# Layer 0: the sort and counting of the far-edge keys divided over two turns of the gather pipeline

A Trainium2 kernel in raw Bass, reviewed for correctness before it was run.

## The reference

~~~python
import numpy as np
import jax
import jax.numpy as jnp
def _softmax(x, axis=-1):
    return jax.nn.softmax(x, axis=axis)
def _gelu(x):
    return jax.nn.gelu(x, approximate=True)
def _silu(x):
    return jax.nn.silu(x)
def _sigmoid(x):
    return jax.nn.sigmoid(x)
def _layernorm(x, axis=-1, eps=1e-05):
    m = jnp.mean(x, axis=axis, keepdims=True)
    v = jnp.var(x, axis=axis, keepdims=True)
    return (x - m) / jnp.sqrt(v + eps)
def _scatter_add(tgt, idx, src, axis=0):
    return tgt.at[idx].add(src)
def _segment_sum(src, seg, n):
    return jax.ops.segment_sum(src, seg, n)
kernel_name = 'mk_gnn_resnorm_d4_gnn_r16_93faec'
def setup_inputs(seed: int=0):
    np.random.seed(seed)
    _w = jnp.asarray
    def _rec_inputs():
        import jax
        import jax.numpy as jnp
        _gk = jax.random.key(seed)
        x = -0.0003713 + 1 * jax.random.normal(jax.random.fold_in(_gk, 1), (6250, 128), jnp.float32)
        src = jax.random.randint(jax.random.fold_in(_gk, 2), (100000,), 0, 6250, jnp.int32)
        dst = jax.random.randint(jax.random.fold_in(_gk, 3), (100000,), 0, 6250, jnp.int32)
        _o = jnp.argsort(dst, stable=True)
        src = src[_o]
        dst = dst[_o]
        edge_attr_16 = 0.000254156 + 0.999948 * jax.random.normal(jax.random.fold_in(_gk, 12), (100000, 16), jnp.float32)
        edge_type_8 = jax.random.randint(jax.random.fold_in(_gk, 14), (100000,), 0, 8, jnp.int32)
        edge_weight1 = jax.random.uniform(jax.random.fold_in(_gk, 15), (100000, 1), jnp.float32, 0.0, 1)
        return (x, src, dst, edge_attr_16, edge_type_8, edge_weight1)
    x, src, dst, edge_attr_16, edge_type_8, edge_weight1 = _rec_inputs()
    def _L0_gnn_setup():
        import jax, jax.numpy as jnp
        import numpy as np
        N_NODES = 6250
        N_EDGES = 100000
        D_IN = 128
        D_OUT = 128
        EPS = 1e-12
        key = jax.random.key(seed)
        k1, k2, k3, k4, k5 = jax.random.split(key, 5)
        x = jax.random.normal(k1, (N_NODES, D_IN), dtype=jnp.float32)
        edge_index = jax.random.randint(k2, (2, N_EDGES), 0, N_NODES, dtype=jnp.int64)
        s = 1.0 / np.sqrt(D_IN)
        W_l = jax.random.uniform(k3, (D_IN, D_OUT), jnp.float32, -s, s)
        b_l = jax.random.uniform(k4, (D_OUT,), jnp.float32, -s, s)
        W_r = jax.random.uniform(k5, (D_IN, D_OUT), jnp.float32, -s, s)
        return {'x': x, 'edge_index': edge_index, 'W_l': W_l, 'b_l': b_l, 'W_r': W_r}
    _L0_gnn_all = _L0_gnn_setup()
    _L0_gnn_in = {k: v for k, v in _L0_gnn_all.items() if k in ('W_l', 'b_l', 'W_r')}
    del _L0_gnn_all
    def _L1_gnn_setup():
        import jax, jax.numpy as jnp
        import numpy as np
        N_NODES = 3125
        N_EDGES = 100000
        IN_FEAT = 128
        OUT_FEAT = 128
        NUM_RELS = 8
        key = jax.random.key(seed)
        k1, k2, k3, k4, k5, k6, k7 = jax.random.split(key, 7)
        x = jax.random.normal(k1, (N_NODES, IN_FEAT), dtype=jnp.float32)
        norm = jax.random.uniform(k2, (N_EDGES, 1), dtype=jnp.float32)
        src = jax.random.randint(k3, (N_EDGES,), 0, N_NODES)
        dst = jax.random.randint(k4, (N_EDGES,), 0, N_NODES)
        rel_type = jax.random.randint(k5, (N_EDGES,), 0, NUM_RELS)
        gain = float(np.sqrt(2.0))
        bound = gain * float(np.sqrt(6.0 / (IN_FEAT + OUT_FEAT)))
        weight = jax.random.uniform(k6, (NUM_RELS, IN_FEAT, OUT_FEAT), dtype=jnp.float32, minval=-bound, maxval=bound)
        bias = jax.random.uniform(k7, (OUT_FEAT,), dtype=jnp.float32, minval=-0.1, maxval=0.1)
        return {'x': x, 'norm': norm, 'weight': weight, 'bias': bias, 'src': src, 'dst': dst, 'rel_type': rel_type}
    _L1_gnn_all = _L1_gnn_setup()
    _L1_gnn_in = {k: v for k, v in _L1_gnn_all.items() if k in ('weight', 'bias')}
    del _L1_gnn_all
    def _L2_gnn_setup():
        import jax, jax.numpy as jnp
        import numpy as np
        N = 6250
        E = 100000
        ANN = 128
        HID = 128
        S = ANN + HID
        L = 5
        MLP_H = 256
        OUT = 128
        def _forward(x, edge_index, W, w_ih, w_hh, b_ih, b_hh, l0_w, l0_b, l1_w, l1_b):
            n = x.shape[0]
            s = W.shape[-1]
            src, dst = (edge_index[0], edge_index[1])
            h = jnp.pad(x, ((0, 0), (0, s - x.shape[-1])))
            def step(h, Wl):
                m = h @ Wl
                agg = jax.ops.segment_sum(m[src], dst, num_segments=n)
                gi = agg @ w_ih.T + b_ih
                gh = h @ w_hh.T + b_hh
                ir, iz, in_ = jnp.split(gi, 3, axis=-1)
                hr, hz, hn = jnp.split(gh, 3, axis=-1)
                r = jax.nn.sigmoid(ir + hr)
                z = jax.nn.sigmoid(iz + hz)
                ng = jnp.tanh(in_ + r * hn)
                h_new = (1.0 - z) * ng + z * h
                return (h_new, None)
            h, _ = jax.lax.scan(step, h, W)
            cat = jnp.concatenate([h, x], axis=-1)
            y = jax.nn.relu(cat @ l0_w.T + l0_b)
            y = jax.nn.relu(y @ l1_w.T + l1_b)
            return y
        key = jax.random.key(seed)
        ks = jax.random.split(key, 12)
        sc = 0.05
        return {'x': jax.random.normal(ks[0], (N, ANN), dtype=jnp.float32), 'edge_index': jax.random.randint(ks[1], (2, E), 0, N, dtype=jnp.int64), 'W': jax.random.normal(ks[2], (L, S, S), dtype=jnp.float32) * sc, 'w_ih': jax.random.normal(ks[3], (3 * S, S), dtype=jnp.float32) * sc, 'w_hh': jax.random.normal(ks[4], (3 * S, S), dtype=jnp.float32) * sc, 'b_ih': jax.random.normal(ks[5], (3 * S,), dtype=jnp.float32) * sc, 'b_hh': jax.random.normal(ks[6], (3 * S,), dtype=jnp.float32) * sc, 'l0_w': jax.random.normal(ks[7], (MLP_H, S + ANN), dtype=jnp.float32) * sc, 'l0_b': jax.random.normal(ks[8], (MLP_H,), dtype=jnp.float32) * sc, 'l1_w': jax.random.normal(ks[9], (OUT, MLP_H), dtype=jnp.float32) * sc, 'l1_b': jax.random.normal(ks[10], (OUT,), dtype=jnp.float32) * sc}
    _L2_gnn_all = _L2_gnn_setup()
    _L2_gnn_in = {k: v for k, v in _L2_gnn_all.items() if k in ('W', 'w_ih', 'w_hh', 'b_ih', 'b_hh', 'l0_w', 'l0_b', 'l1_w', 'l1_b')}
    del _L2_gnn_all
    def _L3_gnn_setup():
        import jax, jax.numpy as jnp
        import numpy as np
        N = 3125
        E = 50000
        D = 128
        DE = 16
        key = jax.random.key(seed)
        ks = jax.random.split(key, 12)
        def lin(k, fan_in, fan_out):
            bound = 1.0 / np.sqrt(fan_in)
            kw, kb = jax.random.split(k)
            W = jax.random.uniform(kw, (fan_in, fan_out), jnp.float32, -bound, bound)
            b = jax.random.uniform(kb, (fan_out,), jnp.float32, -bound, bound)
            return (W, b)
        x = jax.random.normal(ks[0], (N, D), jnp.float32)
        edge_index = jax.random.randint(ks[1], (2, E), 0, N, jnp.int64)
        edge_attr = jax.random.normal(ks[2], (E, DE), jnp.float32)
        eW1, eb1 = lin(ks[3], 2 * D + DE, D)
        eW2, eb2 = lin(ks[4], D, D)
        nW1, nb1 = lin(ks[5], 2 * D, D)
        nW2, nb2 = lin(ks[6], D, D)
        return {'x': x, 'edge_index': edge_index, 'edge_attr': edge_attr, 'eW1': eW1, 'eb1': eb1, 'eW2': eW2, 'eb2': eb2, 'nW1': nW1, 'nb1': nb1, 'nW2': nW2, 'nb2': nb2}
    _L3_gnn_all = _L3_gnn_setup()
    _L3_gnn_in = {k: v for k, v in _L3_gnn_all.items() if k in ('eW1', 'eb1', 'eW2', 'eb2', 'nW1', 'nb1', 'nW2', 'nb2')}
    del _L3_gnn_all
    return {'x': x, 'src': src, 'dst': dst, 'edge_attr_16': edge_attr_16, 'edge_type_8': edge_type_8, 'edge_weight1': edge_weight1, 'L0_gnn_W_l': _L0_gnn_in['W_l'], 'L0_gnn_b_l': _L0_gnn_in['b_l'], 'L0_gnn_W_r': _L0_gnn_in['W_r'], 'L1_gnn_weight': _L1_gnn_in['weight'], 'L1_gnn_bias': _L1_gnn_in['bias'], 'L2_gnn_W': _L2_gnn_in['W'], 'L2_gnn_w_ih': _L2_gnn_in['w_ih'], 'L2_gnn_w_hh': _L2_gnn_in['w_hh'], 'L2_gnn_b_ih': _L2_gnn_in['b_ih'], 'L2_gnn_b_hh': _L2_gnn_in['b_hh'], 'L2_gnn_l0_w': _L2_gnn_in['l0_w'], 'L2_gnn_l0_b': _L2_gnn_in['l0_b'], 'L2_gnn_l1_w': _L2_gnn_in['l1_w'], 'L2_gnn_l1_b': _L2_gnn_in['l1_b'], 'L3_gnn_eW1': _L3_gnn_in['eW1'], 'L3_gnn_eb1': _L3_gnn_in['eb1'], 'L3_gnn_eW2': _L3_gnn_in['eW2'], 'L3_gnn_eb2': _L3_gnn_in['eb2'], 'L3_gnn_nW1': _L3_gnn_in['nW1'], 'L3_gnn_nb1': _L3_gnn_in['nb1'], 'L3_gnn_nW2': _L3_gnn_in['nW2'], 'L3_gnn_nb2': _L3_gnn_in['nb2']}
def reference(x, src, dst, edge_attr_16, edge_type_8, edge_weight1, L0_gnn_W_l, L0_gnn_b_l, L0_gnn_W_r, L1_gnn_weight, L1_gnn_bias, L2_gnn_W, L2_gnn_w_ih, L2_gnn_w_hh, L2_gnn_b_ih, L2_gnn_b_hh, L2_gnn_l0_w, L2_gnn_l0_b, L2_gnn_l1_w, L2_gnn_l1_b, L3_gnn_eW1, L3_gnn_eb1, L3_gnn_eW2, L3_gnn_eb2, L3_gnn_nW1, L3_gnn_nb1, L3_gnn_nW2, L3_gnn_nb2):
    import jax
    import jax.numpy as jnp
    def _L0_gnn_ref(x, edge_index, W_l, b_l, W_r):
        import jax, jax.numpy as jnp
        import numpy as np
        N_NODES = 6250
        N_EDGES = 100000
        D_IN = 128
        D_OUT = 128
        EPS = 1e-12
        n = x.shape[0]
        src = edge_index[0]
        dst = edge_index[1]
        msg = x[src]
        summed = jax.ops.segment_sum(msg, dst, num_segments=n)
        cnt = jax.ops.segment_sum(jnp.ones((msg.shape[0],), x.dtype), dst, num_segments=n)
        mean = summed / jnp.maximum(cnt, 1.0)[:, None]
        out = mean @ W_l + b_l + x @ W_r
        norm = jnp.sqrt(jnp.sum(out * out, axis=-1, keepdims=True))
        return out / jnp.maximum(norm, EPS)
    def _L1_gnn_ref(x, norm, weight, bias, src, dst, rel_type):
        import jax, jax.numpy as jnp
        import numpy as np
        N_NODES = 3125
        N_EDGES = 100000
        IN_FEAT = 128
        OUT_FEAT = 128
        NUM_RELS = 8
        n_nodes = x.shape[0]
        hw = jnp.einsum('ni,rio->rno', x, weight)
        msg = hw[rel_type, src] * norm
        h = jax.ops.segment_sum(msg, dst, num_segments=n_nodes)
        h = jax.nn.relu(h + bias)
        return h
    def _L2_gnn_ref(x, edge_index, W, w_ih, w_hh, b_ih, b_hh, l0_w, l0_b, l1_w, l1_b):
        import jax, jax.numpy as jnp
        import numpy as np
        N = 6250
        E = 100000
        ANN = 128
        HID = 128
        S = ANN + HID
        L = 5
        MLP_H = 256
        OUT = 128
        def _forward(x, edge_index, W, w_ih, w_hh, b_ih, b_hh, l0_w, l0_b, l1_w, l1_b):
            n = x.shape[0]
            s = W.shape[-1]
            src, dst = (edge_index[0], edge_index[1])
            h = jnp.pad(x, ((0, 0), (0, s - x.shape[-1])))
            def step(h, Wl):
                m = h @ Wl
                agg = jax.ops.segment_sum(m[src], dst, num_segments=n)
                gi = agg @ w_ih.T + b_ih
                gh = h @ w_hh.T + b_hh
                ir, iz, in_ = jnp.split(gi, 3, axis=-1)
                hr, hz, hn = jnp.split(gh, 3, axis=-1)
                r = jax.nn.sigmoid(ir + hr)
                z = jax.nn.sigmoid(iz + hz)
                ng = jnp.tanh(in_ + r * hn)
                h_new = (1.0 - z) * ng + z * h
                return (h_new, None)
            h, _ = jax.lax.scan(step, h, W)
            cat = jnp.concatenate([h, x], axis=-1)
            y = jax.nn.relu(cat @ l0_w.T + l0_b)
            y = jax.nn.relu(y @ l1_w.T + l1_b)
            return y
        return _forward(x, edge_index, W, w_ih, w_hh, b_ih, b_hh, l0_w, l0_b, l1_w, l1_b)
    def _L3_gnn_ref(x, edge_index, edge_attr, eW1, eb1, eW2, eb2, nW1, nb1, nW2, nb2):
        import jax, jax.numpy as jnp
        import numpy as np
        N = 3125
        E = 50000
        D = 128
        DE = 16
        row, col = (edge_index[0], edge_index[1])
        edge_input = jnp.concatenate([x[row], x[col], edge_attr], axis=-1)
        h = jax.nn.silu(edge_input @ eW1 + eb1)
        m_ij = jax.nn.silu(h @ eW2 + eb2)
        agg = jax.ops.segment_sum(m_ij, row, num_segments=x.shape[0])
        node_input = jnp.concatenate([x, agg], axis=-1)
        update = jax.nn.silu(node_input @ nW1 + nb1) @ nW2 + nb2
        return x + update
    edge_index = jnp.stack([src, dst])
    x = _layernorm(x + _L0_gnn_ref(x, edge_index, L0_gnn_W_l, L0_gnn_b_l, L0_gnn_W_r), axis=-1)
    x = _layernorm(x + _L1_gnn_ref(x, edge_weight1, L1_gnn_weight, L1_gnn_bias, src, dst, edge_type_8), axis=-1)
    x = _layernorm(x + _L2_gnn_ref(x, edge_index, L2_gnn_W, L2_gnn_w_ih, L2_gnn_w_hh, L2_gnn_b_ih, L2_gnn_b_hh, L2_gnn_l0_w, L2_gnn_l0_b, L2_gnn_l1_w, L2_gnn_l1_b), axis=-1)
    x = _layernorm(x + _L3_gnn_ref(x, edge_index, edge_attr_16, L3_gnn_eW1, L3_gnn_eb1, L3_gnn_eW2, L3_gnn_eb2, L3_gnn_nW1, L3_gnn_nb1, L3_gnn_nW2, L3_gnn_nb2), axis=-1)
    return x
_drawn_inputs = setup_inputs
def setup_inputs(seed=0):
    import zlib
    import numpy as np
    out = dict(_drawn_inputs(seed))
    spreads = {}
    factors = {'edge_attr_16': 8.0, 'L2_gnn_l0_b': 3.191, 'L3_gnn_eb1': 8.0, 'L3_gnn_nb1': 8.0}
    for name, (base, spread) in spreads.items():
        noise = np.random.default_rng([zlib.crc32(name.encode()), seed]).standard_normal(out[name].shape)
        drawn = base * np.exp(spread * noise) if base else spread * noise
        out[name] = jnp.asarray(drawn.astype(out[name].dtype))
    for name, factor in factors.items():
        out[name] = (out[name] * factor).astype(out[name].dtype)
    return out
~~~

## The kernel before

This version passed the check below.

Parts that the change does not touch are left out, as marked.

~~~python
import math
from contextlib import ExitStack
import concourse.bass as bass
from concourse import mybir
F32 = mybir.dt.float32
I32 = mybir.dt.int32
ALU = mybir.AluOpType
ACT = mybir.ActivationFunctionType
AX = mybir.AxisListType
D = 128
LANES = 125
TILES = 50
NODES = LANES * TILES
PAIRS = TILES // 2
PAIR = 2 * LANES
EDGES = 100000
RELS = 8
ATTR = 16
SLOT = 128
WIDE = TILES * SLOT
COLS = 784
PART = 98
PARTS = COLS // PART
RANKS_A_TURN = 4
ROWS, ROWS_BLOCKS = 112, 7
TAIL, TOP = 16, 1024
SIXTEENS = COLS // TAIL
LAST_TURN = 19
STAGES = 146
PLACE_AT = 1 << 6
CODE_AT = PLACE_AT * 128
PAD_PLACE = PLACE_AT + 52
PLACE_BIT, NODE_BIT, LANE_BIT = 23, 10, 3
NODE_BITS = (1 << 13) - 1
LOW_BITS = (1 << LANE_BIT) - 1
LATE_PIECES = 7
assert ROWS * ROWS_BLOCKS == COLS
SPARES = SLOT * COLS - EDGES
FULL_LANES, LAST_EDGES = EDGES // COLS, EDGES % COLS
SPLIT = 112
HALF = 4
GROUP = 16
RING = 32
CHUNKS = -(-((EDGES + TILES * (SLOT - 1)) // SLOT) // RING) * RING
TURNS = CHUNKS // RING
BLOCKS = -(-EDGES // (SLOT * HALF)) * HALF
BLOCK_HALVES = BLOCKS // HALF
GATHERED = -(-EDGES // SLOT)
STRIPS = 6
FIRST_STRIP = TILES - STRIPS
NEAR = -(-(EDGES // TILES * FIRST_STRIP) // SLOT)
NEAR_VISITS = -(-(NEAR + TILES - 1) // HALF) * HALF
FAR = COLS - NEAR
ONE_HOT_NONE = 8192.0
STRIP_WIDE = STRIPS * LANES
CELLS = NODES * STRIP_WIDE
CELL_AT = (PLACE_AT + FIRST_STRIP) * LANES
STRIP_PART = STRIPS // 2
SOURCE_PAIRS = TILES // 2
DENSE_HALVES = 2 * SOURCE_PAIRS
NEAR_HALVES = NEAR // HALF
NEED_NEAR = CHUNKS // HALF
assert NEAR % HALF == 0 and NEAR % TAIL == 0 and STRIPS % 2 == 0
RELAY_LAG = 2
TILE_PART, ROW_PART, NEED_PART, FREE_PART = 0, 32, 64, 96
AHEAD = 3
PITCH = CHUNKS + HALF
assert (PITCH - CHUNKS) * SLOT >= SPARES
ONEHOTS = 4
CREDIT = 8
LAG = 3
DEEP = 16
FETCH = 8
LOADED = 8
TILE_COLS = 8
REC1 = 4
REC2 = 2 + ATTR
REC_LATE = REC2 + 1
LATE = 256
LATE_LAYER0, LATE_LAYER1, LATE_ROUND, LATE_LAST = 0, 10, 46, 62
assert LATE_LAYER0 + LATE_LAYER1 + 4 * LATE_ROUND + LATE_LAST == LATE
STATE = 2 * D
GATES = 3 * STATE
LN_EPS = 1e-5
NORM_EPS = 1e-12
class Steps:
    def __init__(self, eng, sem, start=0):
        self.eng, self.sem, self.done = eng, sem, start
# ... lines 89 to 112 left out
def semaphores(nc, c):
# ... lines 114 to 117 left out
    def sem(name):
        made.append(nc.alloc_semaphore(name))
# ... lines 120 to 122 left out
def tables(nc, c):
    def dram(name, shape, dt=F32):
        return nc.dram_tensor(f"{name}_table", shape, dt, kind="Internal").ap()
# ... lines 126 to 191 left out
def down_runs(level):
    now = [x * y for x, y in zip(signs_of_level(level // 2), signs_of_level(level))]
    found = []
    for r in range(TAIL):
        runs, a = [], 0
        while a < SIXTEENS:
            e = a
            while e < SIXTEENS and now[TAIL * e + r] == now[TAIL * a + r]:
                e += 1
            if now[TAIL * a + r] < 0:
                runs.append((a, e))
            a = e
        found.append(runs)
    groups, r = [], 0
    while r < TAIL:
        e = r
        while e < TAIL and found[e] == found[r]:
            e += 1
        runs = found[r]
        while runs:
            n, period = 1, runs[0][1] - runs[0][0]
            if len(runs) > 1:
                low, size, apart = runs[0][0], runs[0][1] - runs[0][0], runs[1][0] - runs[0][0]
                while (n < len(runs) and runs[n] == (low + n * apart, low + n * apart + size)
                       and low + (n + 1) * apart <= SIXTEENS):
                    n += 1
                period = apart if n > 1 else size
            groups.append((r, e, runs[0][0], n, period, runs[0][1] - runs[0][0]))
            runs = runs[n:]
        r = e
    return groups
def sort_edges(nc, K, T, scattered, src, dst, edge_attr, edge_type, edge_weight):
    with ExitStack() as c:
        def sb(name, shape, dt=F32):
            return c.enter_context(nc.sbuf_tensor(name, shape, dt))
        sem = semaphores(nc, c)
        L, C = SLOT, COLS
        FIVE = 5
        SIGNED = 25
        OVER = -(-(1 << 16) // TILES)
        SC_HALF = 8
        NOW = C - LATE
        BANKS = ((0, 4), (4, 7))
# ... lines 235 to 258 left out
        type_f = sb("type_f", [L, C])
        first, end, last = sb("first", [128, TILES]), sb("end", [128, TILES]), sb("last", [128, TILES])
        base = sb("base", [L, TILES])
        less = sb("less", [128, TILES, TILES])
# ... lines 263 to 274 left out
        WIDTH = ROWS_BLOCKS * SLOT
# ... lines 276 to 284 left out
        count_ps = c.enter_context(nc.psum_tensor("count_ps", [128, 2, 256], F32))
        rank = c.enter_context(nc.psum_tensor("rank", [128, 512], F32))[:, 0:FIVE * (PART + 1)]\
            .rearrange("p (n c) -> p n c", n=FIVE)
        tile_row = c.enter_context(nc.psum_tensor("tile_row", [128, SLOT], F32))[:]
        carry = sb("carry", [L, FIVE, PART + 1])
        first_ps = c.enter_context(nc.psum_tensor("first_ps", [128, 512], F32))[:, 0:2 * TILES]
        swap = [c.enter_context(nc.psum_tensor(f"swap{q}", [128, 512], F32)) for q in range(2)]
        turned = [c.enter_context(nc.psum_tensor(f"turned{q}", [128, 512], F32)) for q in range(2)]
# ... lines 293 to 412 left out
        def _(act):
# ... lines 414 to 447 left out
            for what, n, k, level in network():
# ... lines 449 to 466 left out
                else:
# ... lines 468 to 470 left out
                    P = ROWS if rows else L
# ... lines 472 to 529 left out
        def _(dve):
            step = Steps(dve, step_s)
            square, wide = [128, TILES, TILES], [128, TILE_COLS, TILES]
            numbers = K["iota_row"][:, 0:TILES]
# ... lines 534 to 586 left out
            def tables_of_visits():
                step(dve.tensor_copy(K["chunk_no"][:], chunk_i[:]))
                step(dve.tensor_copy(number_i[:], chunk_i[:]))
                step(dve.tensor_copy(first[:], first_ps[:, TILES:2 * TILES]))
                step(dve.scalar_tensor_tensor(first[:], first_ps[:, 0:TILES], float(SLOT), first[:],
                                              ALU.mult, ALU.add))
                step(dve.tensor_tensor(after_f[:], first[:], chunks[:, 0:TILES], ALU.add))
                whole_chunks(first, start_f)
                whole_chunks(after_f, end)
                step(dve.tensor_single_scalar(slot_t[:], start_f[:], float(NEAR), ALU.is_lt))
                step(dve.tensor_reduce(K["cut"][:], slot_t[:], AX.X, ALU.add))
                step(dve.tensor_tensor(first[:], start_f[:], order[:], ALU.add))
                step(dve.scalar_tensor_tensor(end[:], end[:], 1.0, order[:], ALU.add, ALU.add))
                step(dve.tensor_tensor(end[:], end[:], last[:], ALU.add))
                number = K["chunk_no"][:, :, None].to_broadcast(wide)
                step(dve.tensor_tensor(begun[:], first[:, None, :].to_broadcast(wide), number, ALU.is_le))
                step(dve.tensor_tensor(ended[:], end[:, None, :].to_broadcast(wide), number, ALU.is_le))
                step(dve.tensor_tensor(begun[:], begun[:], ended[:], ALU.subtract))
# ... lines 605 to 626 left out
            def tables_of_tiles():
                order_of_tiles()
                step(dve.tensor_copy(first[:], first_ps[:, 0:TILES]))
                step(dve.tensor_tensor(end[:], first[:], chunks[:, 0:TILES], ALU.add))
                step(dve.tensor_tensor(end[:], end[:], last[:], ALU.add))
                number = K["chunk_no"][:, :, None].to_broadcast(wide)
                step(dve.tensor_tensor(begun[:], first[:, None, :].to_broadcast(wide), number, ALU.is_le))
                step(dve.tensor_tensor(ended[:], end[:, None, :].to_broadcast(wide), number, ALU.is_le))
                step(dve.tensor_tensor(begun[:], begun[:], ended[:], ALU.subtract))
# ... lines 636 to 728 left out
            for what, n, k, level in network():
                if what == "to_rows" or what == "to_chunks":
# ... lines 731 to 735 left out
                    if what == "to_chunks":
                        step(dve.memset(flip[:], 1.0))
                        for low, high, at, count, period, length in down_runs(level):
                            runs = flip[:].rearrange("p (r a) -> p r a", a=SIXTEENS)[:, low:high, at:at + count * period]
                            step(dve.memset(runs.rearrange("p r (n q) -> p r n q", q=period)[:, :, :, 0:length], -1.0))
                        for q, (low, high) in enumerate(BANKS):
                            cols = slice(low * ROWS, high * ROWS)
# ... lines 743 to 752 left out
                P = ROWS if rows else L
# ... lines 754 to 798 left out
            step(dve.scalar_tensor_tensor(by_chunk(code_block[:, 0:BLOCKS]), by_place(tmp_i[:]), float(SLOT),
                                          by_place(spare_i[:]), ALU.mult, ALU.add))
            far_key = K["far_key"].bitcast(I32).rearrange("p (a r) -> p a r", r=TAIL)
            step(dve.tensor_scalar(far_key, by_place(sort_key_i)[:, NEAR // TAIL:SIXTEENS, :], LANE_BIT, LANE_BIT,
                                   ALU.arith_shift_right, ALU.arith_shift_left))
def held(eng, value, low, high):
    return bass.RuntimeValue.of_register_unchecked(eng.to_reg(value)).with_bounds(min_val=low, max_val=high)
class Turn:
    def __init__(self, eng, rnd, i, rounds=1, visits=CHUNKS):
        self.eng, self.rnd, self.i, self.visits = eng, rnd, i, visits
        self.first = i if isinstance(i, int) else None
        total = rounds * (TURNS + 2)
        dense = rnd * DENSE_HALVES + (4 * i if isinstance(i, int) and i < 2 else 2 * i + 4)
# ... lines 812 to 818 left out
    def chunks(self, h=0):
        return self.first is None or self.first * RING + h * HALF < self.visits
    def has(self, b, back=0):
        return self.first is None or 0 <= 2 * self.first + b - LAG - back < TILES
    def place(self, b, back=0):
        return self.two + (b - LAG - back)
# ... lines 825 to 828 left out
    def parity(self, h):
        return (h + h // 4) % 2 if self.first is None or self.first >= 2 else h % 2
    def parts(self, b):
        if self.first is not None and self.first < 2:
            return (0, 1)
        return (b,) if self.first is None or self.first < self.visits // RING else ()
    def source_pair(self, b):
        return 2 * self.first + b if self.first is not None and self.first < 2 else self.i + 2
    def dense_before(self, b, part=None):
        if self.first is not None and self.first < 2:
            return self.dense0 + (2 * b + (part or 0))
        return self.dense0 + (b if self.parts(b) else 0)
    def chunk(self, r):
        if self.first is not None:
            r = min(r, self.visits - self.first * RING)
        return self.half0 * HALF + r
    def column(self, r, n):
# ... lines 846 to 859 left out
PE, DVE, ACTE, SPE = (mybir.EngineType.PE, mybir.EngineType.DVE, mybir.EngineType.Activation, mybir.EngineType.SP)
# ... lines 861 to 969 left out
def phase(nc, name):
    c = ExitStack()
    def sb(n, shape, dt=F32):
        return c.enter_context(nc.sbuf_tensor(f"{name}_{n}", shape, dt))
# ... lines 974 to 976 left out
    def bank(n):
        return c.enter_context(nc.psum_tensor(f"{name}_{n}", [128, 512], F32))
# ... lines 979 to 981 left out
class Norm:
# ... lines 983 to 988 left out
    def moments(self, dve, y, n):
        step = Steps(dve, self.moment_step, n)
        step(dve.bn_stats(self.stats[:], y))
        dve.sem_inc(self.passed, 1)
# ... lines 993 to 997 left out
    def scaled(self, dve, out, y, n):
        step = Steps(dve, self.scale_step, n)
        dve.wait_ge(self.std_ok, n + 1)
        step(dve.reciprocal(self.rstd[:], self.std[:]))
        return dve.tensor_scalar(out, y, self.mean_var[:, 0:1], self.rstd[:], ALU.subtract, ALU.mult)
def layer0(nc, K, T, late, x, w_l, b_l, w_r, rel_weight):
    c, sb, sem, bank = phase(nc, "l0")
    with c:
# ... lines 1006 to 1013 left out
        norm = Norm(sb, sem)
        key_t, count_t = sb("key_t", [FAR, 2 * SLOT]), sb("count_t", [FAR, 2 * SLOT])
        same_t, carried_t = sb("same_t", [FAR, SLOT + 1]), sb("carried_t", [FAR, SLOT])
        chain = sb("chain", [1, 5, FAR + 1])
        count, trash_i, trash = sb("count", [SLOT, FAR]), sb("trash_i", [SLOT, FAR], I32), sb("trash", [SLOT, FAR])
# ... lines 1019 to 1027 left out
        S = GatherSems(sem, "g")
# ... lines 1029 to 1036 left out
        trash_made, cells_ok, celled = sem("trash_made"), sem("cells_ok"), sem("celled")
        far_ps_ok, far_step = sem("far_ps_ok"), sem("far_step")
        KEY_KEPT, KEYS_SORTED, RUNS_COUNTED, CHAINED, RUNS_ENDED = 4, 18, 21, 29, 35
        far_ps = [numbers[:, k * SLOT:(k + 1) * SLOT] for k in range(1, 4)]
# ... lines 1041 to 1043 left out
        FIRST = D // 2 + 1
        def sums(col, n=FIRST):
            return ahalves[0:LANES, :, bass.ds(col, n)]
        def xrow(col):
            return state[0:LANES, bass.ds(col, D)]
        def x1row(col):
            return state[0:LANES, bass.ds(col + WIDE, D)]
        @block.sync
        def _(sp):
            sp.dma_start(state[0:LANES, 0:WIDE], x.rearrange("(p t) f -> p (t f)", p=LANES)).then_inc(loaded, 16)
            sp.dma_start(wl[:], w_l).then_inc(loaded, 16)
            sp.dma_start(wr[:], w_r).then_inc(loaded, 16)
            sp.dma_start(bl[:], b_l.rearrange("(a f) -> a f", a=1)).then_inc(loaded, 16)
            for r in range(RELS):
                sp.dma_start(relw[:, r * D:(r + 1) * D], rel_weight[r]).then_inc(loaded, 16)
            relay_rows(nc, sp, K, S, 0)
            sp.wait_ge(stored, 16 * TILES)
        @block.gpsimd
        def _(pool):
            pool.memset(K["rows"][:, :, D:D + 1], 1.0).then_inc(ones_set, 1)
            pool.memset(K["rows"][:, :, D + 1:D + 2], 0.0).then_inc(ones_set, 1)
            pool.iota(trash_i[:], pattern=[[SLOT, FAR]], base=CELLS + CELL_AT, channel_multiplier=1)\
                .then_inc(trash_made, 1)
            gather_rows(pool, K, S, x, D, 0, 0)
            pool.wait_ge(cells_ok, 1)
            for c in range(FAR):
                pool.indirect_dma_start(
                    out=T["dense"], out_offset=bass.IndirectOffsetOnAxis(ap=cell_i[:, c:c + 1], axis=0),
                    in_=count[:, c:c + 1], in_offset=None).then_inc(celled, 16)
            pool.wait_ge(celled, 16 * FAR)
        @block.tensor
        def _(pe):
            pe.sem_inc(S.summed, CREDIT)
            pe.wait_ge(ones_set, 2)
            def count_far():
                pe.wait_ge(far_step, KEY_KEPT - 1)
                pe.transpose(far_ps[0][0:FAR, :], K["far_key"], K["ident"][:]).then_inc(far_ps_ok, 1)
                pe.wait_ge(far_step, KEYS_SORTED)
                pe.transpose(far_ps[0][:, 0:FAR], key_t[:, 0:SLOT], K["ident"][0:FAR, 0:FAR])
                pe.transpose(far_ps[1][:, 0:FAR], key_t[:, SLOT - 1:2 * SLOT - 1], K["ident"][0:FAR, 0:FAR])
                pe.wait_ge(far_step, RUNS_COUNTED)
                pe.transpose(far_ps[2][:, 0:FAR], count_t[:, SLOT - 1:2 * SLOT - 1], K["ident"][0:FAR, 0:FAR])\
                    .then_inc(far_ps_ok, 1)
                pe.wait_ge(far_step, CHAINED)
                pe.matmul(far_ps[0][0:FAR, 0:1], chain[:, 4, 0:FAR], K["ones"][0:1, 0:1], start=True, stop=True)
                pe.matmul(far_ps[0][0:FAR, 1:2], chain[:, 2, 1:FAR + 1], K["ones"][0:1, 0:1], start=True, stop=True)\
                    .then_inc(far_ps_ok, 1)
                pe.wait_ge(far_step, RUNS_ENDED)
                pe.transpose(far_ps[1][:, 0:FAR], carried_t[:], K["ident"][0:FAR, 0:FAR]).then_inc(far_ps_ok, 1)
            def body(turn):
                if turn.first == 2:
                    count_far()
                for b in range(2):
                    now, back = columns_of_places(nc, pe, PE, K, turn, b)
                    for n in range(4):
                        if turn.chunks():
                            sum_half(nc, pe, K, S, prod, turn, 4 * b + n, D + 2)
                        if n == 1 and back is not None:
                            pe.wait_ge(x1_ok, turn.place(b, 1) + 1)
                            pe.transpose(x1t_ps[:, 0:LANES], x1[:], K["ident"][0:LANES, 0:LANES])\
                                .then_inc(x1t_ps_ok, 1)
                        if n == 1 and now is not None:
                            if turn.first == 1:
                                pe.wait_ge(loaded, 16 * 12)
                            pe.wait_ge(mean_ok, turn.place(b) + 1)
                            pe.transpose(both_ps[:, 0, 0:LANES], mean[:, 0:D], K["ident"][0:LANES, 0:LANES])
                            pe.wait_ge(xs_ok, turn.place(b) + 1)
                            pe.transpose(both_ps[:, 1, 0:LANES], xs[:], K["ident"][0:LANES, 0:LANES])\
                                .then_inc(both_ps_ok, 1)
                        if n == 2 and back is not None:
                            pe.wait_ge(x1t_ok, turn.place(b, 1) + 1)
                            if turn.has(b, 2):
                                pe.wait_ge(rel_ok, turn.place(b, 1) * 2)
                            for q in range(2):
                                pe.matmul(rel_ps[q][0:LANES, :], x1t[:, 0:LANES], relw[:, q * 512:(q + 1) * 512],
                                          start=True, stop=True).then_inc(rel_ps_ok, 1)
                        if n == 2 and now is not None:
                            pe.wait_ge(both_ok, turn.place(b) + 1)
                            pe.matmul(out_ps[0:LANES, 0:D], both_t[:, 0, 0:LANES], wl[:], start=True, stop=False)
                            pe.matmul(out_ps[0:LANES, 0:D], both_t[:, 1, 0:LANES], wr[:], start=False, stop=False)
                            pe.matmul(out_ps[0:LANES, 0:D], K["ones"][0:1, 0:LANES], bl[:], start=False, stop=True)\
                                .then_inc(out_ok, 1)
            turns(pe, 0, body)
        @block.scalar
        def _(act):
            table = T["rel"].rearrange("(p t r) f -> p t (r f)", p=LANES, r=RELS)
            def body(turn):
                for b in range(2):
                    now, back = columns_of_places(nc, act, ACTE, K, turn, b)
                    for n in range(4):
                        if n == 0 and now is not None:
                            if turn.first == 1:
                                act.wait_ge(loaded, 16 * 12)
                            act.copy(xs[:], xrow(now)).then_inc(xs_ok, 1)
# ... lines 1138 to 1151 left out
                                act.wait_ge(stored, turn.place(b, 1) * 16)
                            for q in range(2):
                                act.wait_ge(rel_ps_ok, turn.place(b, 1) * 2 + (q + 1))
                                act.copy(relrow[:, q * 512:(q + 1) * 512], rel_ps[q][0:LANES, :]).then_inc(rel_ok, 1)
                            tile = numbers_of(nc, act, ACTE, K["slot_tile1"], turn.place_in_round(b, 1), 1, TILES - 1)[0]
                            act.wait_ge(rel_ok, turn.place(b, 1) * 2 + 2)
                            act.dma_start(table[:, bass.ds(tile, 1), :].rearrange("p t f -> p (t f)"), relrow[:])\
                                .then_inc(stored, 16)
                        if n == 2 and now is not None:
                            act.wait_ge(out_ok, turn.place(b) + 1)
                            act.copy(o[:], out_ps[0:LANES, 0:D]).then_inc(o_ok, 1)
                            act.wait_ge(square_ok, turn.place(b) + 1)
                            act.activation(length[:], ss[:], ACT.Sqrt).then_inc(length_ok, 1)
                        if n == 3 and now is not None:
                            norm.deviation(act, K, turn.place(b))
            act.copy(agg[:].rearrange("p (t n) -> p t n", n=SLOT),
                     K["zeros"][:, None, :].to_broadcast([128, 2 * TILES, SLOT])).then_inc(zeroed, 1)
            done = 0
            for n in range(0, TILES, 5):
                starts = numbers_of(nc, act, ACTE, K["place_start"], n, 5, BLOCKS - 1)
                for k, start in enumerate(starts):
                    if done:
                        act.wait_ge(weight_step, done)
                    act.copy(weight_visit[:, bass.ds(start + (n + k), reach(n + k))],
                             K["weight_block"][:, bass.ds(start, reach(n + k))]).then_inc(weight_step, 1)
                    done += 1
            act.wait_ge(weight_step, done)
            act.copy(K["rec"][:, 3, 0:CHUNKS], weight_visit[:, 0:CHUNKS])
            turns(act, 0, body)
        @block.vector
        def _(dve):
            def count_far():
                step = Steps(dve, far_step)
                key, runs, ends = key_t[:, 0:SLOT], count_t[:, 0:SLOT], same_t[:, 1:SLOT + 1]
                far_i = K["far_key"].bitcast(I32)
                step(dve.memset(key_t[:], 0.0))
                step(dve.memset(count_t[:], 0.0))
                step(dve.memset(chain[:], 0.0))
                dve.wait_ge(far_ps_ok, 1)
                step(dve.tensor_copy(carried_t[:], far_ps[0][0:FAR, :]))
                assert step.done == KEY_KEPT
                of, to = carried_t[:], key
                for apart in (64, 32, 16, 8, 4, 2, 1):
                    (low, high), (least, most) = (
                        (v[:, :, 0, :], v[:, :, 1, :])
                        for v in (a.rearrange("p (n two k) -> p n two k", two=2, k=apart) for a in (of, to)))
                    step(dve.tensor_tensor(least, low, high, ALU.min))
                    step(dve.tensor_tensor(most, low, high, ALU.max))
                    of, to = to, of
                assert step.done == KEYS_SORTED
                step(dve.memset(same_t[:], 0.0))
                step(dve.tensor_tensor(same_t[:, 1:SLOT], key_t[:, 1:SLOT], key_t[:, 0:SLOT - 1], ALU.is_equal))
                step(dve.tensor_tensor_scan(runs, same_t[:, 0:SLOT], K["ones"][0:FAR, :], 0.0, ALU.mult, ALU.add))
                assert step.done == RUNS_COUNTED
                dve.wait_ge(far_ps_ok, 2)
                step(dve.tensor_copy(K["far_key"], far_ps[0][:, 0:FAR]))
                first_key, last_key, last_run = K["far_key"][0:1, :], far_ps[1][0:1, 0:FAR], far_ps[2][0:1, 0:FAR]
                last, run, link, whole, carry = (chain[:, k, :] for k in range(5))
                step(dve.tensor_copy(last[:, 1:FAR + 1], last_key))
                step(dve.tensor_copy(run[:, 1:FAR + 1], last_run))
                step(dve.tensor_tensor(whole[:, 1:FAR + 1], first_key, last[:, 1:FAR + 1], ALU.is_equal))
                step(dve.tensor_tensor(link[:, 0:FAR], first_key, last[:, 0:FAR], ALU.is_equal))
                step(dve.tensor_tensor(whole[:, 0:FAR], whole[:, 0:FAR], link[:, 0:FAR], ALU.mult))
                step(dve.tensor_tensor(run[:, 0:FAR], run[:, 0:FAR], link[:, 0:FAR], ALU.mult))
                step(dve.tensor_tensor_scan(carry[:, 0:FAR], whole[:, 0:FAR], run[:, 0:FAR], 0.0, ALU.mult, ALU.add))
                assert step.done == CHAINED
                dve.wait_ge(far_ps_ok, 3)
                step(dve.tensor_copy(same_t[:, SLOT:SLOT + 1], far_ps[0][0:FAR, 1:2]))
                step(dve.tensor_scalar(carried_t[:], key, key_t[:, 0:1], far_ps[0][0:FAR, 0:1], ALU.is_equal, ALU.mult))
                step(dve.tensor_tensor(runs, runs, carried_t[:], ALU.add))
                step(dve.tensor_tensor(carried_t[:], runs, ends, ALU.mult))
                step(dve.tensor_tensor(carried_t[:], runs, carried_t[:], ALU.subtract))
                step(dve.scalar_tensor_tensor(carried_t[:], key, 2.0 ** (PAD_PLACE - 127), carried_t[:],
                                              ALU.is_lt, ALU.mult))
                assert step.done == RUNS_ENDED
                step(dve.tensor_scalar(part_i[:], far_i, NODE_BIT, NODE_BITS, ALU.arith_shift_right, ALU.bitwise_and))
                step(dve.tensor_copy(cell[:], part_i[:]))
                step(dve.tensor_scalar(part_i[:], far_i, PLACE_BIT, None, ALU.arith_shift_right))
                step(dve.tensor_scalar(part_f[:], part_i[:], float(LANES), None, ALU.mult))
                step(dve.scalar_tensor_tensor(cell[:], cell[:], float(STRIP_WIDE), part_f[:], ALU.mult, ALU.add))
                step(dve.tensor_scalar(part_i[:], far_i, LANE_BIT, SLOT - 1, ALU.arith_shift_right, ALU.bitwise_and))
                step(dve.tensor_copy(part_f[:], part_i[:]))
                step(dve.tensor_tensor(cell[:], cell[:], part_f[:], ALU.add))
                dve.wait_ge(trash_made, 1)
                step(dve.tensor_copy(trash[:], trash_i[:]))
                step(dve.tensor_tensor(cell[:], cell[:], trash[:], ALU.subtract))
                dve.wait_ge(far_ps_ok, 4)
                step(dve.tensor_copy(count[:], far_ps[1][:, 0:FAR]))
                step(dve.scalar_tensor_tensor(cell[:], count[:], 0.0, cell[:], ALU.is_gt, ALU.mult))
                step(dve.tensor_tensor(cell[:], cell[:], trash[:], ALU.add))
                step(dve.tensor_scalar(cell_i[:], cell[:], float(CELL_AT), None, ALU.subtract))
                dve.sem_inc(cells_ok, 1)
            def body(turn):
                if turn.first == 2:
                    count_far()
                for b in range(2):
                    now, back = columns_of_places(nc, dve, DVE, K, turn, b)
                    for n in range(4):
                        if turn.chunks():
                            add_half(nc, dve, K, S, prod, turn, 4 * b + n, lambda col, p: (
                                sums(col), p[0:LANES, 0:D + 2].rearrange("p (s n) -> p s n", s=2)), numbers)
                        if n == 0 and back is not None:
                            norm.scaled(dve, x1[:], y[:], turn.place(b, 1)).then_inc(x1_ok, 1)
                        if n == 0 and now is not None:
                            dve.wait_ge(S.added, turn.chunk(b * GROUP) + CREDIT)
                            step = Steps(dve, mean_step, turn.place(b) * 2)
                            step(dve.tensor_single_scalar(cnt[:], ahalves[0:LANES, 1, bass.ds(now + (D - FIRST), 1)],
                                                          1.0, ALU.max))
                            step(dve.reciprocal(inv[:], cnt[:]))
                            dve.tensor_scalar(mean[:].rearrange("p (s n) -> p s n", s=2), sums(now), inv[:], None,
                                              ALU.mult).then_inc(mean_ok, 1)
                        if n == 2 and now is not None:
                            step = Steps(dve, sum_step, turn.place(b) * 2)
                            dve.wait_ge(o_ok, turn.place(b) + 1)
                            step(dve.tensor_tensor(sq[:], o[:], o[:], ALU.mult))
                            step(dve.tensor_reduce(ss[:], sq[:], AX.X, ALU.add))
                            dve.tensor_single_scalar(ss[:], ss[:], NORM_EPS * NORM_EPS, ALU.max).then_inc(square_ok, 1)
                        if n == 3 and now is not None:
                            step = Steps(dve, length_step, turn.place(b) * 2)
                            dve.wait_ge(length_ok, turn.place(b) + 1)
                            step(dve.reciprocal(inv_length[:], length[:]))
                            step(dve.scalar_tensor_tensor(y[:], o[:], inv_length[:], xrow(now),
                                                          ALU.mult, ALU.add))
                            norm.moments(dve, y[:], turn.place(b))
            dve.tensor_copy(numbers[:, 0:SLOT], K["iota_row"][:]).then_inc(numbered, 1)
            step = Steps(dve, code_step)
            for n in range(0, TILES, 5):
                starts = numbers_of(nc, dve, DVE, K["place_start"], n, 5, BLOCKS - 1)
# ... lines 1280 to 1336 left out
def layer1(nc, K, T, late, bias, w_ih, w_hh, b_ih, b_hh, l0_w, l1_w):
    c, sb, sem, bank = phase(nc, "l1")
    with c:
# ... lines 1340 to 1346 left out
        S = GatherSems(sem, "g")
# ... lines 1348 to 1423 left out
        def _(dve):
            def body(turn):
                for b in range(2):
                    now, _ = columns_of_places(nc, dve, DVE, K, turn, b)
                    for n in range(4):
# ... lines 1429 to 1431 left out
                        if n == 0 and now is not None:
                            step = Steps(dve, sum_step, turn.place(b) * 2)
                            dve.wait_ge(S.added, turn.chunk(b * GROUP) + CREDIT)
                            step(dve.tensor_tensor(y[:], sums(now), bias_all[:], ALU.add))
# ... lines 1436 to 1451 left out
def layer2(nc, K, T, late, w, l0_b, l1_b, e_w1, e_b1, rounds):
    c, sb, sem, bank = phase(nc, "l2")
    with c:
# ... lines 1455 to 1466 left out
        S = GatherSems(sem, "g")
# ... lines 1468 to 1493 left out
        LAST = rounds - 1
        STORED = 16 * PAIRS
# ... lines 1496 to 1528 left out
        def _(pe):
            def product(b, gate, pairs, first=True, end=True):
                for s in range(2):
                    out = slice(gate * STATE + s * D, gate * STATE + (s + 1) * D)
                    for n, (weight, of) in enumerate(pairs):
                        last = pe.matmul(b[:, s, 0:LANES], weight[:, n % 2, out], of[n % 2],
                                         start=first and n == 0, stop=end and n == len(pairs) - 1)
                return last
            def combine(rnd):
# ... lines 1538 to 1619 left out
            def last_body(turn):
                for b in range(2):
                    now, back = columns_of_places(nc, pe, PE, K, turn, b)
                    odd = (b + 1) % 2
                    for n in range(4):
# ... lines 1625 to 1651 left out
                        if n == 2 and now is not None:
                            if turn.first == 1:
                                pe.wait_ge(loaded, 16 * 5)
                            if turn.has(b, 1):
# ... lines 1656 to 1671 left out
        def _(act):
# ... lines 1673 to 1712 left out
            def load_next(turn, b, rnd):
                if turn.first == 0 and b == 0 or not turn.parts(b):
                    return
                if len(turn.parts(b)) == 2 or b == 0:
# ... lines 1717 to 1797 left out
        def _(dve):
# ... lines 1799 to 1821 left out
            def gate(turn, n, b, col):
# ... lines 1823 to 1834 left out
                if n == 3:
                    old = state[:, :, nodes(col)]
                    step = Steps(dve, new_step, place * 2)
                    dve.wait_ge(n_ok, place + 1)
                    step(dve.tensor_tensor(dd[:, :, 0:LANES], old, ng[:, :, 0:LANES], ALU.subtract))
# ... lines 1840 to 1876 left out
            def last_body(turn):
                for b in range(2):
                    now, _ = columns_of_places(nc, dve, DVE, K, turn, b)
                    odd = (b + 1) % 2
                    for n in range(4):
                        if turn.chunks(4 * b + n):
                            near_half(turn, b, n, following=False)
                        if n == 1 and turn.has(b, 1):
                            step = Steps(dve, y_step, turn.place_in_round(b, 1) * 2)
                            dve.wait_ge(y_ps_ok, turn.place_in_round(b, 1) + 1)
                            step(dve.tensor_tensor(y[:], y_ps[0:LANES, :], b1[:], ALU.add))
# ... lines 1888 to 1898 left out
def edge_mlp(nc, K, T, late, row_in, e_w1, e_w2, e_b2, n_w1, n_b1, n_w2, n_b2, out):
    c, sb, sem, bank = phase(nc, "l3")
    with c:
        HALVES = CHUNKS // HALF
        W = HALF * D
        LEAD = 2
        NODE_LAG = 4
# ... lines 1906 to 1948 left out
        def _(sp):
            table = T["slots2"].rearrange("(p q) w -> p q w", p=128)
            out_rows = out.rearrange("(p t) f -> p t f", p=LANES)
            STORE_LAG = NODE_LAG + 3
# ... lines 1953 to 2102 left out
        def _(dve):
            def step(i, off):
# ... lines 2105 to 2141 left out
                if k is not None:
                    col = node_column(dve, DVE, k)
                    step = Steps(dve, y_step, k * 2)
                    dve.wait_ge(yn_ps_ok, k + 1)
                    if i is not None or k > 0:
# ... lines 2147 to 2156 left out
def gnn(nc, x, src, dst, edge_attr_16, edge_type_8, edge_weight1, L0_gnn_W_l, L0_gnn_b_l, L0_gnn_W_r,
# ... lines 2158 to 2160 left out
    with ExitStack() as c:
        K = {}
        def buffers(*specs):
            for name, shape, *dt in specs:
                K[name] = c.enter_context(nc.sbuf_tensor(name, shape, *(dt or [F32])))
        T = tables(nc, c)
# ... lines 2167 to 2173 left out
        def sems(name, n):
            return [c.enter_context(nc.semaphore(f"{name}{r}")) for r in range(n)]
        buffers(("w_area", [128, 3 * 2 * GATES]), ("place_start", [1, TILES], I32))
        K["w_ih_t"], K["w_hh_t"], K["w_comb"] = (
            K["w_area"][:, k * 2 * GATES:(k + 1) * 2 * GATES].rearrange("p (s g) -> p s g", s=2) for k in range(3))
        K["far_key"] = K["w_area"][:, 4 * BLOCKS:4 * BLOCKS + FAR]
        K["code_block"], K["weight_block"] = (K["w_area"][:, k * 2 * BLOCKS:(k + 1) * 2 * BLOCKS] for k in range(2))
        sort_edges(nc, K, T, sems("scattered", 2), src, dst, edge_attr_16, edge_type_8, edge_weight1)
        buffers(("agg", [128, 2 * WIDE]), ("state", [128, 2 * WIDE]))
        late = Late(K, T, *sems("late_loaded", 1), *sems("late_scattered", 1))
        with ExitStack() as g:
            def scoped(*specs):
                for name, shape, *dt in specs:
                    K[name] = g.enter_context(nc.sbuf_tensor(name, shape, *(dt or [F32])))
# ... lines 2188 to 2195 left out
_INS = ["x", "src", "dst", "edge_attr_16", "edge_type_8", "edge_weight1", "L0_gnn_W_l", "L0_gnn_b_l", "L0_gnn_W_r",
# ... lines 2197 to 2199 left out
_OUTS = [((NODES, D), "float32")]
def kernel(**inputs):
# ... lines 2202 to 2207 left out
    for name in _INS:
        a = _np.ascontiguousarray(inputs[name])
        arrays[f"in_{name}_dram"] = a
        args.append(nc.dram_tensor(f"in_{name}_dram", a.shape, _mybir.dt.from_np(a.dtype), kind="ExternalInput").ap())
    for i, (shape, dtype) in enumerate(_OUTS):
        dt = _mybir.dt.from_np(_np.dtype(dtype))
        args.append(nc.dram_tensor(f"out_{i}_dram", shape, dt, kind="ExternalOutput").ap())
# ... lines 2215 to 2219 left out
~~~

## The change

Layer 0 turns, sorts and counts the far keys to build the cells for the dense scatter, and until now did so in one stretch before turn 2. The change divides this work. `turn_far` clears the buffers, transposes the keys and runs the seven min/max merge passes before turn 1, and `count_far` counts runs and computes cell numbers before turn 2. Both engines keep one step semaphore, continued from `KEYS_SORTED`, so that the Vector engine's long pause is spread over two turns.

~~~diff
--- before.py
+++ after.py
@@ -1074,11 +1074,12 @@
         @block.tensor
         def _(pe):
             pe.sem_inc(S.summed, CREDIT)
             pe.wait_ge(ones_set, 2)
-            def count_far():
+            def turn_far():
                 pe.wait_ge(far_step, KEY_KEPT - 1)
                 pe.transpose(far_ps[0][0:FAR, :], K["far_key"], K["ident"][:]).then_inc(far_ps_ok, 1)
+            def count_far():
                 pe.wait_ge(far_step, KEYS_SORTED)
                 pe.transpose(far_ps[0][:, 0:FAR], key_t[:, 0:SLOT], K["ident"][0:FAR, 0:FAR])
                 pe.transpose(far_ps[1][:, 0:FAR], key_t[:, SLOT - 1:2 * SLOT - 1], K["ident"][0:FAR, 0:FAR])
                 pe.wait_ge(far_step, RUNS_COUNTED)
@@ -1090,8 +1091,10 @@
                     .then_inc(far_ps_ok, 1)
                 pe.wait_ge(far_step, RUNS_ENDED)
                 pe.transpose(far_ps[1][:, 0:FAR], carried_t[:], K["ident"][0:FAR, 0:FAR]).then_inc(far_ps_ok, 1)
             def body(turn):
+                if turn.first == 1:
+                    turn_far()
                 if turn.first == 2:
                     count_far()
                 for b in range(2):
                     now, back = columns_of_places(nc, pe, PE, K, turn, b)
@@ -1179,12 +1182,11 @@
             act.copy(K["rec"][:, 3, 0:CHUNKS], weight_visit[:, 0:CHUNKS])
             turns(act, 0, body)
         @block.vector
         def _(dve):
-            def count_far():
+            key, runs, ends = key_t[:, 0:SLOT], count_t[:, 0:SLOT], same_t[:, 1:SLOT + 1]
+            def turn_far():
                 step = Steps(dve, far_step)
-                key, runs, ends = key_t[:, 0:SLOT], count_t[:, 0:SLOT], same_t[:, 1:SLOT + 1]
-                far_i = K["far_key"].bitcast(I32)
                 step(dve.memset(key_t[:], 0.0))
                 step(dve.memset(count_t[:], 0.0))
                 step(dve.memset(chain[:], 0.0))
                 dve.wait_ge(far_ps_ok, 1)
@@ -1198,8 +1200,11 @@
                     step(dve.tensor_tensor(least, low, high, ALU.min))
                     step(dve.tensor_tensor(most, low, high, ALU.max))
                     of, to = to, of
                 assert step.done == KEYS_SORTED
+            def count_far():
+                step = Steps(dve, far_step, KEYS_SORTED)
+                far_i = K["far_key"].bitcast(I32)
                 step(dve.memset(same_t[:], 0.0))
                 step(dve.tensor_tensor(same_t[:, 1:SLOT], key_t[:, 1:SLOT], key_t[:, 0:SLOT - 1], ALU.is_equal))
                 step(dve.tensor_tensor_scan(runs, same_t[:, 0:SLOT], K["ones"][0:FAR, :], 0.0, ALU.mult, ALU.add))
                 assert step.done == RUNS_COUNTED
@@ -1241,8 +1246,10 @@
                 step(dve.tensor_tensor(cell[:], cell[:], trash[:], ALU.add))
                 step(dve.tensor_scalar(cell_i[:], cell[:], float(CELL_AT), None, ALU.subtract))
                 dve.sem_inc(cells_ok, 1)
             def body(turn):
+                if turn.first == 1:
+                    turn_far()
                 if turn.first == 2:
                     count_far()
                 for b in range(2):
                     now, back = columns_of_places(nc, dve, DVE, K, turn, b)
~~~

## The check

The check is the build for the chip, then a run in the instruction-level simulator with its race detector on. The run must end, and the outputs must be finite and agree with the reference within bounds. The ways it can end:

A. it passes
B. a data race: two accesses to the same memory (SBUF, PSUM or DRAM) that nothing orders, a PSUM bank conflict among them
C. a semaphore race: a wait that different increments can meet, or an increment or clear that is not ordered with a wait and can change what the wait sees
D. deadlock or hang: instructions wait on each other for ever, whether the build finds the cycle, the simulator stops, or the run times out
E. NaN or inf turns up in an output or on the way
F. wrong values: finite, but they differ from the reference by more than the check allows
G. a read of memory that was never written or still holds another tile's data, or an access out of bounds
H. the build refuses the kernel: no space, an operand or instruction that the hardware rules do not allow, or a check of the builder such as low-precision accumulation
I. the chip stops the program with an error

## The review, before the run

**Step counts.** In `turn_far` three memsets give `far_step` = 3. The copy into `carried_t` gives 4 = `KEY_KEPT`, and seven passes of two steps give 18 = `KEYS_SORTED`. `count_far` resumes with `Steps(dve, far_step, KEYS_SORTED)`, so `RUNS_COUNTED` 21, `CHAINED` 29 and `RUNS_ENDED` 35 still hold. `far_ps_ok` still goes 1, 2, 3, 4 in the order awaited. Safe.

**Order of turns.** Turns 1 and 2 are both unrolled, since existing code already tests `turn.first == 1` and `turn.first == 2`. PE and DVE enter each new function at the same turn. DVE blocks on `far_ps_ok` 1 only after its turn 0, and PE supplies it after its own turn 0. The old wait at turn 2 had the same shape, so no cycle is seen.

**SBUF data.** `far_key` occupies `w_area` columns 3136 to 3231, past both block tables, and is overwritten only in `count_far` after `far_ps_ok` 2. After seven swaps the sorted keys are in `key_t[:, 0:SLOT]`. The zero columns 128 to 255 stay from the memset. `key_t`, `count_t` and `chain` have no other user shown. `key, runs, ends` are views hoisted to a scope both functions see. Safe.

**The `numbers` bank.** `far_ps[k]` are columns 128 to 511 of `numbers`. Columns 0 to 127 hold the iota row, which is passed to DVE's `add_half` in every half, evidently to build one-hots. PE therefore writes a bank that DVE keeps reading. The Trainium skill's PSUM page says that two engines in one bank and quadrant collide even on disjoint columns.

- First transpose: `pe.wait_ge(far_step, KEY_KEPT - 1)` is met only by DVE's memsets inside `turn_far`. DVE then stays at `dve.wait_ge(far_ps_ok, 1)`. The bank is fenced.
- Second pair, before the change: `pe.wait_ge(far_step, KEYS_SORTED)` was met while DVE was inside the same function. DVE touched no PSUM before `far_ps_ok` 2. The bank was fenced.
- Second pair, now: value 18 is reached before DVE's turn 1 body. When PE reaches turn 2 the wait is already satisfied and says nothing about DVE's eight `add_half` calls in turn 1. PE goes straight on to write `far_ps[0]` and `far_ps[1]`.

**Can PE be there while DVE still reads `numbers`?** PE's last work in turn 1 is `sum_half` of half 7, which needs that half's one-hot and a free product bank. If there are two product banks, as `CREDIT = 8` suggests, PE needs only half 5 to have been added. DVE may still be in `add_half` 6 or 7.

The helper body is not shown. `AHEAD = 3`, `ONEHOTS = 4` and the `following` argument of `near_half` suggest that one-hots are built ahead. The calls guarded by `turn.chunks()` end with turn 25, yet turn 26 needs all 832 chunks added. So `add_half(h)` seems to add half h itself and to build a later half's one-hot. DVE would then read `numbers` for halves 9 and 10 in calls 6 and 7, with nothing ordering those reads before PE's two transposes.

It would be safe only if each one-hot were built in its own half, because `sum_half` 7 would then cover the last read.

**Rest of `count_far`.** The later transposes and matmuls wait on 21, 29 and 35, which are reached only inside DVE's `count_far`, so they are fenced.

**Numerics and legality.** The instructions and operands are the same as before. The colliding columns are disjoint, so a bank conflict should be reported before any value goes wrong.

**Least trust:** PE's `pe.wait_ge(far_step, KEYS_SORTED)` at the head of `count_far`. It still protects `key_t`, but no longer protects the bank.

A 0.20, B 0.69, C 0.02, D 0.04, E 0.01, F 0.02, G 0.01, H 0.005, I 0.005

Forecast: B

## The result

The version failed with a data race.

~~~text
PsumBankConflict: PSUM bank conflict (core 0): PE WRITE(l0_numbers) and the earlier DVE READ(l0_numbers) both use PSUM bank 5, partitions 0-31, and nothing orders them: the earlier instruction is DVE instruction #1972 and engine PE is only synchronized with DVE instructions through #1971. Two engines may not access one 2048-byte PSUM bank within the same 32-partition quadrant at the same time, reads included and whether or not their bytes overlap (here partitions 0-127 on DVE and 0-127 on PE): the bank is one single-ported RAM per partition and the hardware does not arbitrate. On trn2 the NEFF runs to completion and NRT reports TRAINIUM_NC_ERROR_TYPE_PSUM_COLLISION (NRT_EXEC_COMPLETED_WITH_ERR, code 1004), a colliding read can return corrupted data and a colliding Activation or DVE write is mostly dropped; measured for every pairing of a PE write, an Activation read or write and a DVE read or write in one block, clean across quadrants and across banks. Order the two with a semaphore wait, or put them on different banks. (neuron-cc's scheduler fences such pairs, in a pass concourse does not run; Tile serializes the accesses to each PSUM bank.)
Prior Instruction I-17198 : DVE TensorTensor out=[dt.float32@onehot_set:[[2000, 128], [1, 500]]] in=[dt.float32@l0_numbers_set:[[512, 128], [0, 4], [1, 125]], dt.float32@rec_set+908:[[3376, 128], [1, 4], [0, 125]]] op=AluOpType.is_equal  update:S[l0_g_onehot]++1
Current Instruction I-13495 :  PE Matmult wait:S[l0_far_step]>=18 out=[dt.float32@l0_numbers_set+128:[[512, 128], [1, 96]]] in=[dt.float32@ident_set:[[128, 96], [1, 96]], dt.float32@l0_key_t_set:[[256, 96], [1, 128]]] start_tensor_calc=True stop_tensor_calc=True is_transpose=True tile_size=(128, 128) tile_position=(0, 0) 
~~~

## The repair

A later version passed the same check. Against the failing version:

~~~diff
--- before.py
+++ after.py
@@ -1073,19 +1073,19 @@
             pool.wait_ge(celled, 16 * FAR)
         @block.tensor
         def _(pe):
             pe.sem_inc(S.summed, CREDIT)
             pe.wait_ge(ones_set, 2)
             def turn_far():
                 pe.wait_ge(far_step, KEY_KEPT - 1)
                 pe.transpose(far_ps[0][0:FAR, :], K["far_key"], K["ident"][:]).then_inc(far_ps_ok, 1)
             def count_far():
-                pe.wait_ge(far_step, KEYS_SORTED)
+                pe.wait_ge(far_step, KEYS_SORTED + 1)
                 pe.transpose(far_ps[0][:, 0:FAR], key_t[:, 0:SLOT], K["ident"][0:FAR, 0:FAR])
                 pe.transpose(far_ps[1][:, 0:FAR], key_t[:, SLOT - 1:2 * SLOT - 1], K["ident"][0:FAR, 0:FAR])
                 pe.wait_ge(far_step, RUNS_COUNTED)
                 pe.transpose(far_ps[2][:, 0:FAR], count_t[:, SLOT - 1:2 * SLOT - 1], K["ident"][0:FAR, 0:FAR])\
                     .then_inc(far_ps_ok, 1)
                 pe.wait_ge(far_step, CHAINED)
                 pe.matmul(far_ps[0][0:FAR, 0:1], chain[:, 4, 0:FAR], K["ones"][0:1, 0:1], start=True, stop=True)
                 pe.matmul(far_ps[0][0:FAR, 1:2], chain[:, 2, 1:FAR + 1], K["ones"][0:1, 0:1], start=True, stop=True)\
                     .then_inc(far_ps_ok, 1)
~~~

## Why

**The fault.** `numbers` is one PSUM bank with two uses. Columns 0 to 127 hold the iota row that the Vector engine compares against to build one-hots. Columns 128 to 511 are `far_ps`, which PE writes. Their columns are disjoint but the bank is shared, so PE may write only while DVE is known not to be reading.

Before the change, DVE's turn-2 `count_far` held the whole sequence from the memsets to `RUNS_ENDED`. Steps 3 and 18 were both reached inside it, after all of turn 1's one-hot reads. After step 18 DVE read no `numbers` column before `dve.wait_ge(far_ps_ok, 2)`. So PE's `pe.wait_ge(far_step, KEYS_SORTED)` said two things: the keys are sorted, and DVE is off the bank.

The change moved steps 1 to 18 into `turn_far`, before turn 1's body. Three memsets, one copy and seven passes of two give 18 before DVE starts the body. DVE then reads `numbers` throughout turn 1. At turn 2 PE's wait for 18 has long been met, so it orders nothing against those reads. PE goes on to the first transpose of `count_far`.

**The message.** The current instruction has `wait:S[l0_far_step]>=18`, writes `l0_numbers_set+128` in 96 columns and reads `l0_key_t_set`. That is `pe.transpose(far_ps[0][:, 0:FAR], key_t[:, 0:SLOT], ...)`. The prior instruction is an `is_equal` reading 125 columns of `l0_numbers_set` from column 0 and incrementing `l0_g_onehot`.

Its other input starts at `rec_set+908` with a partition pitch of 3376. If `rec` has four rows (`REC1 = 4`, and row 3 is used), each is 844 wide, and 908 is row 1, column 64. Two turns of `RING = 32` end at chunk 63, so chunk 64 opens turn 2. The read must precede DVE's `count_far`, because DVE cannot pass `far_ps_ok` 2 until PE's pair of transposes is done. So the one-hot of turn 2's first half is built before turn 2, and no sum PE has made in turn 1 waits for it. PE is synchronized through #1971; the read is #1972.

**The repair.** One line changes: `pe.wait_ge(far_step, KEYS_SORTED + 1)`. Step 19 is `step(dve.memset(same_t[:], 0.0))`, the first step of DVE's `count_far`, which follows the whole of turn 1's body in DVE's in-order queue. After it DVE runs an SBUF compare and an SBUF scan, then stops at `dve.wait_ge(far_ps_ok, 2)`, whose value only the third transpose of PE's `count_far` brings to 2. Both ends of the window are closed again.

This is a cure, because it orders the accesses and leaves both uses of the bank in place. The data wait on 18 is implied by 19.

The rest of the change plays no part. `Steps(dve, far_step, KEYS_SORTED)` and the hoisted views are sound. The first transpose in `turn_far` is still fenced, since its value 3 is reached inside DVE's `turn_far` just before DVE waits for `far_ps_ok` 1. The later waits (21, 29, 35) are reached inside DVE's `count_far`.

**Not settled.** The bodies of `add_half` and `sum_half` are left out. How far ahead one-hots are built, which PE wait covered #1971, and how many later reads were also exposed are therefore not shown.

## On a chip

It would do harm on a chip whenever the two accesses overlap in time: the Trainium skill's PSUM page reports that a TensorE write and a VectorE read in one bank and quadrant collide even on disjoint columns, with status 1004 and mostly wrong data for the reader. Here the reader builds a one-hot, so wrong sums would be the likely result; that last step is inferred from the code, and no chip run is shown.

## The review in hindsight

The forecast was right, and for the right place. The deciding step was to ask of each PE wait where DVE stands when the value is reached: "value 18 is reached before DVE's turn 1 body", against step 3, which is still reached inside DVE's `turn_far`. It then judged the remaining escape unlikely, inferring from `turn.chunks()` ending with turn 25, `AHEAD` and `following` that one-hots are built before their own half. The tool's prior instruction bears this out.

One detail came out differently. The review put the exposed reads at halves 9 and 10 in turn 1's count, on a guess of two product banks. The reported read, taken as column 64 of `rec`, is half 8, so exposure begins at least one half earlier than it said. The forecast did not depend on this.

## What to carry to other kernels

When a block of work is split and its first part moved earlier, list every wait on a semaphore value that the moved part raises. Ask what else that wait was ordering besides the data it is named for. A value once reached inside a stretch where the producer was quiet may now be reached before that producer goes back to a shared PSUM bank. Disjoint columns do not help; wait for a step that comes after the producer's last access to the bank before the write, as the repair does with `KEYS_SORTED + 1`, and check that the producer cannot return to the bank until the write is done, as `dve.wait_ge(far_ps_ok, 2)` ensures here.
